# A change to a kernel

A Trainium2 kernel in raw Bass for eight cores. Each change is traced through the code before it is run; then its result is given, and at the end why.

## The inputs

From the reference program:

~~~python
kernel_name = 'mk_conv_preact_d2_conv_nchw256_r2_b7f186'
~~~

The reference program's inputs, by name, type and shape, before any split over the cores:

~~~text
x: float32 [16, 128, 56, 56]
L0_conv_ke_w: float32 [128, 16, 3, 3]
L0_conv_ke_g: float32 [128]
L0_conv_ke_b: float32 [128]
L0_conv_em1_w: float32 [64, 128, 1, 1]
L0_conv_em1_g: float32 [64]
L0_conv_em1_b: float32 [64]
L0_conv_em2_w: float32 [144, 32, 1, 1]
L0_conv_em2_bias: float32 [144]
L0_conv_gn_g: float32 [144]
L0_conv_gn_b: float32 [144]
L0_conv_c1_w: float32 [128, 64, 1, 1]
L0_conv_c1_g: float32 [128]
L0_conv_c1_b: float32 [128]
L0_conv_bn_g: float32 [128]
L0_conv_bn_b: float32 [128]
L0_conv_se1_w: float32 [64, 128, 1, 1]
L0_conv_se1_bias: float32 [64]
L0_conv_se_g: float32 [64]
L0_conv_se_b: float32 [64]
L0_conv_se2_w: float32 [256, 64, 1, 1]
L0_conv_se2_bias: float32 [256]
L1_conv_offset_w: float32 [18, 128, 3, 3]
L1_conv_offset_b: float32 [18]
L1_conv_deform_w: float32 [128, 128, 3, 3]
L1_conv_gn_gamma: float32 [128]
L1_conv_gn_beta: float32 [128]
~~~

## The kernel

This version passes the check below. Parts that the changes do not touch are left out, as marked.

~~~python
from contextlib import ExitStack
import numpy as np
import concourse.bass as bass
from concourse import mybir
from concourse.alu_op_type import AluOpType as ALU
ACT = mybir.ActivationFunctionType
F32 = mybir.dt.float32
F32R = mybir.dt.float32r
BF16 = mybir.dt.bfloat16
I32 = mybir.dt.int32
C = 128
CORES = 8
IMAGES = 2
HW = 56
PIX = HW * HW
PADW = HW + 2
TAPS = 9
ROWS = 8
CHUNKS = HW // ROWS
CPX = ROWS * HW
EPS = 1e-5
BN_SCALE = float(np.float32(1.0) / np.sqrt(np.float32(1.0 + EPS)))
HID = 64
SP = 8
KGROUPS = C // SP
REACH = 2
WIN = 11
TSTEP = WIN - 2 * (REACH + 1)
TILES = (HW - WIN) // TSTEP + 1
EDGE = WIN - REACH - 1
# ... lines 31 to 43 stand in the diff
COLS = 3
STAGED = COLS * QUARTER
KE_GROUPS = (((0,), (1, 2), (3,), (4, 5), (6,)), ((0, 1), (2,), (3, 4), (5,), (6,)))
KE_BUFFER = ((0, 1, 0, 1, 0), (1, 0, 1, 0, 1))
FIRST_ROWS = tuple(len(groups[0]) * ROWS + 1 for groups in KE_GROUPS)
SLOW_ROWS = 2
SLOW_SRC = SLOW_ROWS * HW
# ... lines 51 to 75 left out
    at = tuple(range(n)) if last else SAMPLES_AT
    return [at.index(t)] if t in at else []
SAMPLES_AT = (0, 1, 3, 4, 6, 7)
BANDS = IMAGES * TILES
def band_of(g):
    return ORDERS[g // TILES][g % TILES]
PARTS = [[range(0, TILES)]] * (BANDS - 1) + [[range(0, TILES // 2), range(TILES // 2, TILES)]]
# ... lines 83 to 88 stand in the diff
WINDOWS_AT = (0, 3, 6)
def new_chunks(order):
    need, seen = [], set()
    for s in range(TILES):
        rows = range(START[order[s]], START[order[s]] + SIZE[order[s]])
# ... lines 94 to 97 left out
NEW_CHUNKS = [new_chunks(order) for order in ORDERS]
def ring_uses():
# ... lines 100 to 105 left out
    for s in range(1, BANDS + 1):
# ... lines 107 to 114 left out
        uses[s][TAPS] += [("sample", s - 1, k) for k in pieces_at(band_of(s - 1), TAPS, s == BANDS)]
    share(BANDS, TAPS, BANDS - 1, 1, range(TAPS))
    return uses, work
def hats_at(g, t):
# ... lines 119 to 126 stand in the diff
PAIR_FIRST, PAIR_SECOND = (1, 3), (2, 4)
PAIR_ADDED = (3, 5)
# ... lines 129 to 135 stand in the diff
        out += [("ke", n, c, row) for row in range(COLS)] + [("k", n, c), ("c1", n, c), ("v", n, c)]
    if 1 <= c <= CHUNKS:
        out += [("em1", n, c - 1), ("h", n, c - 1)]
    if c >= 2:
        out += [("em2", n, c - 2)]
# ... lines 141 to 145 left out
def work_order():
    ke = lambda n, c: [("ke", n, c, row) for row in range(COLS)] + [("k", n, c)]
    c1 = lambda n, c: [("c1", n, c), ("v", n, c)]
    em1 = lambda n, c: [("em1", n, c), ("h", n, c)]
    em2 = lambda n, c: [("em2", n, c), ("w_stats", n, c)]
# ... lines 151 to 153 left out
    for c in range(CHUNKS + 2):
        turn = part_b_pieces(0, c)
        if c == 0:
# ... lines 157 to 183 stand in the diff
    for u in range(CHUNKS * TAPS):
        c, p = divmod(u, TAPS)
# ... lines 186 to 257 left out
ORDER_PLACE = {stage: i for i, stage in enumerate(ORDER_OF_WORK)}
SMALLS = ("x_mean", "w_mean", "rows", "hidden", "logits", "x1_mean", "d_mean", "far")
SMALL = {stage: i for i, stage in enumerate(stage for stage in ORDER_OF_WORK if stage[0] in SMALLS)}
ROOTS = ("x_scale", "w_scale", "x1_scale", "d_scale")
ROOT = {stage: i for i, stage in enumerate(stage for stage in ORDER_OF_WORK if stage[0] in ROOTS)}
# ... lines 263 to 268 stand in the diff
            if latest.get(b) is not None and latest[b] not in before:
                before.append(latest[b])
            latest[b] = use
            taken[b] = len(places)
        places[use] = banks, before
# ... lines 274 to 282 left out
    step = None
    for stage, *at in ORDER_OF_WORK:
# ... lines 285 to 294 left out
        elif stage == "tap":
            n, c, p = at
            u = c * TAPS + p
            if n == 0:
                take(("tap", n, u), (1, 2, 5)[u % 3])
            else:
                take(("tap", n, u), u % 4 if step is None else side(step))
        elif stage == "off" and at[2] == 0:
# ... lines 303 to 310 stand in the diff
            for i, p, taps in CONV_WORK[step][t]:
                if taps[0] == 0:
                    held.add(ring(("conv", i, p)))
                if taps[-1] == TAPS - 1:
                    b = places["conv", i, p][0][0]
# ... lines 316 to 320 left out
BANKS = bank_uses()
class Steps:
    def __init__(self, sem, per):
        self.sem, self.per = sem, per
    def value(self, image, k):
        return image * self.per + k
def build(nc, dram):
    x_d, out_d = dram["x"], dram["out"]
    ctx = ExitStack()
    with ctx:
        def sb(name, shape, dt=F32, scope=ctx):
            return scope.enter_context(nc.sbuf_tensor(name, shape, dt))
        def sem(name, per=0):
            s = ctx.enter_context(nc.semaphore(name))
            return Steps(s, per)
# ... lines 336 to 348 left out
        off_w = sb("off_w", [C, TAPS, REP])
        def_w = sb("def_w", [C, TAPS, C])
        se1_w = sb("se1_w_sb", [C, HID])
# ... lines 352 to 358 stand in the diff
        idle = sb("idle", [C, 4])
        x_0 = sb("x_0", [C, PIX])
        x_1 = sb("x_1", [C, PIX])
        k_im = sb("k_im", [C, PIX])
# ... lines 363 to 387 left out
        far = sb("far", [C, IMAGES * rounds + 2])
# ... lines 389 to 392 left out
        with ExitStack() as early:
            stage = [sb(f"stage_{i}", [STAGED, QUARTERS, n * PADW], scope=early) for i, n in enumerate(staged_rows)]
            vp_0 = sb("vp_0", [C, PADW, PADW], scope=early)
            h_0 = sb("h_0", [C, PIX], F32R, scope=early)
# ... lines 397 to 402 stand in the diff
        xp_of = xp_0, xp
        vp_of = vp_0, vp
        h_of = h_0, h_im
        k_of = d_im, k_im
# ... lines 407 to 410 left out
        R_of = R_0, y_im[:, :].bitcast(BF16)[0:OFFK, 0:PIX]
# ... lines 412 to 417 left out
        diag = y_im[:, 2 * CPX:2 * CPX + TAPS * C].rearrange("p (t c) -> p t c", t=TAPS)
        w_full = y_im[:, 2 * CPX + TAPS * C:2 * CPX + (TAPS + 3) * C].rearrange("p (t c) -> p t c", t=3)
        slow_parts = [SLOW_CHUNKS * C, TAPS * CPX, CPX, 2 * CPX]
        slow_at = [sum(slow_parts[:i]) for i in range(len(slow_parts))]
        slow_g, slow_samp, slow_x, slow_y = (fields[:, at:at + n] for at, n in zip(slow_at, slow_parts))
# ... lines 423 to 428 stand in the diff
        small = bank[7]
        pair_in = sem("pair_in")
# ... lines 431 to 433 left out
        coords_in = sem("coords_in")
# ... lines 435 to 486 left out
        off_mid = sem("off_mid", rounds)
        off_ready = sem("off_ready", rounds)
# ... lines 489 to 498 stand in the diff
        slot_mm = sem("slot_mm")
        slot_read = sem("slot_read")
# ... lines 501 to 504 left out
        slow_in = sem("slow_in")
# ... lines 506 to 529 left out
        PROD_SLOTS = CHUNKS - len(PAIR_ADDED)
# ... lines 531 to 541 left out
        def s_tap(q):
            return s_of(q // TAPS)[:, q % TAPS].rearrange("p r w -> p (r w)")
        def group(k):
            return range(WIN_TILES * k, min(WIN_TILES * (k + 1), TILES))
        def across(tiles):
            return slice(START[tiles[0]], START[tiles[-1]] + SIZE[tiles[-1]])
# ... lines 548 to 559 stand in the diff
        N_POOL = 1 + 4 * len(PADDED)
        N_VECS = 8
        AX = mybir.AxisListType.X
        def norm_small(j):
            return gs_tmp[:, j % 2, 0:3], gs_tmp[:, j % 2, 3:4]
        def of(n, i):
            first = n % IMAGES * 4 + i
# ... lines 567 to 577 left out
        def offsets_split(engine, ops, n, i, parts, rests):
            rows = len(OFF_ROUNDS[i]) * REP
            second, third, rest = parts[0:rows, 1, i, :], parts[0:rows, 2, i, :], rests[0:rows, i, :]
            engine.wait_ge(off_rest.sem, off_rest.value(n, i + 1))
            ops.tensor_copy(second, rest).then_inc(off_mid.sem, 1)
            engine.wait_ge(off_mid.sem, off_mid.value(n, i + 1))
            ops.tensor_tensor(third, rest, second, ALU.subtract).then_inc(off_ready.sem, 1)
        block = ctx.enter_context(nc.Block())
        @block.sync
        def _(sp):
            def load_x(n):
                for i, (lo, hi) in enumerate(((0, HALF * CPX), (HALF * CPX, PIX))):
                    sp.dma_start(x_of[n][:, lo:hi], x_d[n][:, lo:hi]).then_inc(x_in[n][i].sem, 16)
            def stage_image(n):
                for g, (cs, b) in enumerate(zip(KE_GROUPS[n], KE_BUFFER[n])):
                    if g < 2:
                        sp.wait_ge(xp_ready.sem, xp_ready.value(n, g + 1))
                    if g >= 2:
                        sp.wait_ge(ke_mm.sem, ke_mm.value(n, KE_GROUPS[n][g - 2][-1] + 1))
                    elif n > 0:
                        before = max(i for i, used in enumerate(KE_BUFFER[n - 1]) if used == b)
                        sp.wait_ge(ke_mm.sem, ke_mm.value(n - 1, KE_GROUPS[n - 1][before][-1] + 1))
                    size = (len(cs) * ROWS + 2) * PADW - 2
                    for i in range(QUARTERS):
                        rows = xp_of[n][i * QUARTER:(i + 1) * QUARTER].rearrange("p h w -> p (h w)")
                        for col in range(COLS):
                            at = cs[0] * ROWS * PADW + col
                            sp.dma_start(stage[b][col * QUARTER:(col + 1) * QUARTER, i, 0:size], rows[:, at:at + size]
                                         ).then_inc(staged[g].sem, 16)
            def load_coords(n):
                sp.wait_ge(r_cleared.sem, n + 1)
                sp.dma_start(R_of[n][3 * REP:OFFK, :], dram["coords"]).then_inc(coords_in.sem, 16)
            def move_offsets(n, parts, R):
                for i, cs in enumerate(OFF_ROUNDS):
                    sp.wait_ge(off_ready.sem, off_ready.value(n, i + 1))
                    for j, c in enumerate(cs):
                        for a in range(3):
                            sp.dma_start(R[a * REP:a * REP + OFFCH, c * CPX:(c + 1) * CPX], parts[j * REP:j * REP + OFFCH, a, i, :]
                                         ).then_inc(off_moved[c].sem, 16)
            def store_out(n, d, index, ends):
                at = 0
                for end in ends:
                    sp.wait_ge(y2_ready.sem, y2_ready.value(n, end))
                    sp.dma_start(out_d[index][:, at * CPX:end * CPX], d[:, at * CPX:end * CPX]).then_inc(out_stored.sem, 16)
                    at = end
            sp.dma_start(pair_avg[:], dram["pair_avg"]).then_inc(pair_in.sem, 16)
            load_x(0)
# ... lines 625 to 634 stand in the diff
            for n in range(IMAGES):
                store_out(n, d_of[n], n, OUT_PARTS[n])
            stored = 16 * sum(len(ends) for ends in OUT_PARTS)
# ... lines 638 to 644 stand in the diff
                sp.wait_ge(out_stored.sem, stored + 16 * IMAGES)
        @block.gpsimd
        def _(pool):
            pool.memset(half_neg[:], -0.5).then_inc(pool_set.sem, 1)
            for im in PADDED:
                for edge in (0, PADW - 1):
# ... lines 651 to 656 stand in the diff
                                   ).then_inc(gn_rstd.sem, 1)
            def take_wait(i):
                pool.tensor_tensor(idle[:, i % 4:i % 4 + 1], half_neg[:], half_neg[:], ALU.mult)
            def add(n, c, j):
# ... lines 661 to 667 left out
                pool.tensor_tensor(y, y, prod(n, (c * ADDS + j) % PROD_SLOTS), ALU.add).then_inc(added.sem, 1)
            def windows(g, k):
# ... lines 670 to 677 left out
                for j in range(len(group(k))):
                    last = pool.tensor_copy(
                        win[:, w % 2, j * SRC:(j + 1) * SRC].rearrange("p (r w) -> p r w", w=WIN),
                        xp1_of[d][:, y:y + WIN, x + TSTEP * j:x + TSTEP * j + WIN])
                last.then_inc(win_copied.sem, 1)
            def clear_offsets(n):
                pool.wait_ge(x1_moments_ready.sem, n + 1)
                pool.memset(R_of[n][0:3 * REP, :], 0.0).then_inc(r_cleared.sem, 1)
            def x1_first(n, i):
                pool.wait_ge(y_scaled.sem, y_scaled.value(n, i + 1))
                pool.tensor_tensor(chunk(x_of[n], i), chunk(x_of[n], i), chunk(y_of[n], i), ALU.add).then_inc(x1_part.sem, 1)
            def final_sum(n, i, d, x):
                pool.wait_ge(d_ready.sem, d_ready.value(n, i + 1))
                pool.tensor_tensor(chunk(d, i), chunk(d, i), chunk(x, i), ALU.add).then_inc(y2_ready.sem, 1)
# ... lines 692 to 714 left out
            with pool.If(pool.value_load(flag_i[0:1, 0:1], min_val=0, max_val=C) > 0):
                for m in range(IMAGES):
                    root(m, slow_root(m), GN_X1)
                    pool.wait_ge(xp1_ready.sem, xp1_ready.value(IMAGES + m + 1, 0))
                    for k in range(SLOW_GROUPS):
# ... lines 720 to 723 left out
                        pool.tensor_copy(rows3(win[:, k % 2, 0:WIN_TILES * SLOW_SRC]),
                                         xp1[:, y:y + SLOW_ROWS * WIN_TILES, 1:1 + HW]).then_inc(slow_copied.sem, 1)
# ... lines 726 to 731 left out
        def _(act):
            act.wait_ge(pool_set.sem, N_POOL)
            nc.scalar.activation(idle[:, 0:1], half_neg[:], ACT.Relu)
            def normalise_x(n):
                act.wait_ge(xp_scale.sem, n + 1)
                for rows in (slice(0, FIRST_ROWS[n]), slice(FIRST_ROWS[n], HW)):
                    nc.scalar.activation(inner(xp_of[n])[:, rows, :], rows3(x_of[n][:])[:, rows, :], ACT.Identity,
                                         scale=rstd[:, of(n, GN_X)], bias=shift[:, of(n, 0)]
                                         ).then_inc(xp_ready.sem, 1)
            def normalise_x1(n, x, to):
                act.wait_ge(xp1_scale.sem, n + 1)
                r = slice(0, NORM_ROWS)
                nc.scalar.activation(inner(to)[:, r, :], rows3(x[:])[:, r, :], ACT.Identity,
                                     scale=rstd[:, of(n, GN_X1)], bias=shift[:, of(n, 1)]
                                     ).then_inc(xp1_ready.sem, 1)
            def k_relu(n, c):
# ... lines 748 to 753 stand in the diff
            def v_scale(n, c):
                act.wait_ge(c1_mm.sem, c1_mm.value(n, c + 1))
                nc.scalar.activation(shifted(vp_of[n], 4, c), rows3(bank[BANKS["c1", n, c][0][0]][:, 0:CPX]), ACT.Identity,
                                     scale=bns[:, 1:2], bias=vec("c1_b")).then_inc(v_ready.sem, 1)
            def h_relu(n, c):
# ... lines 759 to 764 left out
                nc.scalar.activation(h_full[:, u % 2, :], z[HID:C], ACT.Relu, scale=bns[HID:C, 2:3],
                                     bias=vec("em1_b")[HID:C]).then_inc(h_read.sem, 1)
            def y_relu(n, c):
                act.wait_ge(added.sem, added.value(n, (c + 1) * ADDS))
                nc.scalar.activation(chunk(y_of[n], c), chunk(y_of[n], c), ACT.Relu, scale=bns[:, 3:4],
                                     bias=vec("bn_b"), accum_out=sums[:, 1, n, c:c + 1]).then_inc(y_ready.sem, 1)
            def y_scale(n, i):
                if i == 0:
                    act.wait_ge(att_chain.sem, att_chain.value(n + 1, 0))
                nc.scalar.activation(chunk(y_of[n], i), chunk(y_of[n], i), ACT.Copy, scale=att[:, 0:1]).then_inc(y_scaled.sem, 1)
            def offsets_first(n, i, place, parts):
                rows = len(OFF_ROUNDS[i]) * REP
                act.wait_ge(off_mm.sem, off_mm.value(n, i + 1))
                nc.scalar.activation(parts[0:rows, 0, i, :], place[0:rows, 0:CPX], ACT.Identity,
                                     bias=vec("offset_b", rows)).then_inc(off_hi.sem, 1)
            def read_sample(i, k):
# ... lines 781 to 784 left out
                src = bank[BANKS["sample", i, k][0][0]][:, 0:nt * n]
                to = field_of(i)[:, t0:t0 + nt, :, across(tiles)]
                if len(tiles) == 1:
                    to = to.rearrange("p t r w -> p (t r) w")
                    src = src.rearrange("p (q w) -> p q w", w=SIZE[tiles[0]])
# ... lines 790 to 796 stand in the diff
                act.wait_ge(slot_mm.sem, SLOT["conv", i, p] + 1)
# ... lines 798 to 825 stand in the diff
                act.wait_ge(logit_ready.sem, n + 1)
                nc.scalar.activation(att[:, 4:6], att[:, 2:4], ACT.Exp).then_inc(exp_ready.sem, 1)
            def finish(n, i, d):
                act.wait_ge(d_scale.sem, n + 1)
                nc.scalar.activation(chunk(d, i), chunk(d, i), ACT.Relu, scale=shift[:, of(n, 2)], bias=shift[:, of(n, 3)]
# ... lines 831 to 855 left out
            with act.If(act.value_load(flag_i[0:1, 0:1], min_val=0, max_val=C) > 0):
                act.wait_ge(late_in.sem, N_LATE)
                for m in range(IMAGES):
# ... lines 859 to 861 left out
                    for c in range(CHUNKS):
                        for t in range(TAPS):
# ... lines 864 to 868 left out
                            nc.scalar.activation(slow_x[0:SLOW_SRC], slow_x[0:SLOW_SRC], ACT.Relu, scale=-1.0,
                                                 bias=1.0).then_inc(slow_hx.sem, 1)
                            for u in range(SLOW_CHUNKS):
                                if u >= 2:
                                    act.wait_ge(slow_s.sem, r * SLOW_CHUNKS + u - 1)
                                nc.scalar.activation(slow_y[0:SLOW_SRC, u % 2, :], bank[1][0:SLOW_SRC, 0:CPX], ACT.Abs,
                                                     bias=slow_bias[:, u:u + 1]).then_inc(slow_ay.sem, 1)
# ... lines 876 to 884 left out
        def _(dve):
# ... lines 886 to 1035 left out
            def x1_sum(n, i):
# ... lines 1037 to 1042 left out
                if i >= 2:
                    c = i - 2
                    dve.wait_ge(x1_ready.sem, x1_ready.value(n, c + 1))
                    last = nc.vector.bn_stats(st[:, c, :], chunk(x, c))
# ... lines 1047 to 1056 left out
            def normalise_x1(n, x, to):
                dve.wait_ge(xp1_scale.sem, n + 1)
                r = slice(NORM_ROWS, HW)
                nc.vector.tensor_scalar(inner(to)[:, r, :], rows3(x[:])[:, r, :], rstd[:, of(n, GN_X1)], shift[:, of(n, 1)],
                                        ALU.mult, ALU.add).then_inc(xp1_ready.sem, 1)
            def offsets_rest(n, i, place, parts, rests):
                rows = len(OFF_ROUNDS[i]) * REP
                dve.wait_ge(off_hi.sem, off_hi.value(n, i + 1))
                nc.vector.scalar_tensor_tensor(rests[0:rows, i, :], place[0:rows, 0:CPX], vec("offset_b", rows), parts[0:rows, 0, i, :],
                                               ALU.add, ALU.subtract).then_inc(off_rest.sem, 1)
            def offsets_reach(n, i, parts):
                rows = len(OFF_ROUNDS[i]) * REP
# ... lines 1069 to 1071 left out
            def far_most():
# ... lines 1073 to 1075 left out
                nc.vector.tensor_scalar(far[:, n + 1:n + 2], far[:, n:n + 1], float(REACH), None, ALU.is_ge
                                        ).then_inc(far_ready.sem, 1)
            def far_flag():
                i = SMALL["far",]
                dve.wait_ge(small_mm.sem, i + 1)
# ... lines 1081 to 1097 stand in the diff
                place = bank[BANKS["sources", w][0][0]]
                dve.wait_ge(win_mm.sem, w + 1)
                if g:
                    dve.wait_ge(slot_mm.sem, SLOT["sample", g - 1, last_piece(band_of(g - 1), tiles[-1])] + 1)
                nc.vector.tensor_copy(gT[:, tiles[0]:tiles[-1] + 1, :], place[0:SRC, 0:len(tiles) * C].rearrange(
                    "p (j c) -> p j c", c=C)).then_inc(win_read.sem, 1)
            def band_stats(g):
                d, s = divmod(g, TILES)
                b = band_of(g)
                dve.wait_ge(slot_read.sem, SLOT["conv", g, len(PARTS[g]) - 1] + 1)
# ... lines 1108 to 1117 stand in the diff
                    band_stats(g - 3)
                if g == BANDS and t == TAPS:
                    band_stats(g - 2)
                    band_stats(g - 1)
            def d_moments(n):
                dve.wait_ge(d_stats.sem, (n + 1) * TILES)
                moments(chain(d_chain, n), std[:], MV_D, d_moments_ready)
            def d_norm(n, i, j):
# ... lines 1126 to 1131 left out
                nc.vector.tensor_tensor(shift[:, of(n, 3)], vec("gn_beta"), tmp, ALU.subtract).then_inc(d_scale.sem, 1)
            def final_sum(n, i):
                d = d_of[n]
                dve.wait_ge(d_ready.sem, d_ready.value(n, i + 1))
                nc.vector.tensor_tensor(chunk(d, i), chunk(d, i), chunk(x_of[n], i), ALU.add).then_inc(y2_ready.sem, 1)
# ... lines 1137 to 1162 left out
            with dve.If(dve.value_load(flag_i[0:1, 0:1], min_val=0, max_val=C) > 0):
                for m in range(IMAGES):
# ... lines 1165 to 1177 left out
                    for c in range(CHUNKS):
                        for t in range(TAPS):
                            r = (m * CHUNKS + c) * TAPS + t
                            dve.wait_ge(slow_hx.sem, r + 1)
                            for u in range(SLOW_CHUNKS):
                                dve.wait_ge(slow_ay.sem, r * SLOW_CHUNKS + u + 1)
                                ay = slow_y[0:SLOW_SRC, u % 2, :]
                                nc.vector.tensor_scalar(ay, ay, 1.0, -1.0, ALU.min, ALU.add).then_inc(slow_uy.sem, 1)
# ... lines 1186 to 1192 left out
                        nc.vector.bn_stats(std[:, c, :], bank[5][:, 0:CPX]).then_inc(slow_stats.sem, 1)
# ... lines 1194 to 1197 left out
        def _(pe):
            mm = nc.tensor.matmul
            def bank_free(*use):
                for kind, *at in BANKS[use][1]:
                    if kind in SMALLS:
                        pe.wait_ge(small_read.sem, SMALL[(kind, *at)] + 1)
                    elif kind == "ke":
                        pe.wait_ge(k_ready.sem, k_ready.value(at[0], at[1] + 1))
                    elif kind == "c1":
                        pe.wait_ge(v_ready.sem, v_ready.value(at[0], at[1] + 1))
                    elif kind == "em1":
                        pe.wait_ge(h_read.sem, h_read.value(at[0], at[1] + 1))
                    elif kind == "em2":
                        pe.wait_ge(em2_read.sem, em2_read.value(at[0], at[1] + 1))
                    elif kind == "tap":
                        pe.wait_ge(prod_ready.sem, prod_ready.value(at[0], at[1] + 1))
                    elif kind == "off":
# ... lines 1215 to 1220 stand in the diff
                        pe.wait_ge(slot_read.sem, SLOT[(kind, *at)] + 1)
            def keep_clock(times, chunks=0):
# ... lines 1223 to 1226 left out
            def group_mean(kind, ready, image):
                pe.wait_ge(ready.sem, image + 1)
                mm(small[:, 0:3], pair_avg[:], mv[:, kind, :], start=True, stop=True).then_inc(small_mm.sem, 1)
            def kernel_mean(n):
                pe.wait_ge(w_moments_ready.sem, n + 1)
                mm(small[:, 0:3], gsel[:], mvw[:], start=True, stop=False)
                mm(small[:, 0:3], gsel[last_tap], mvw2, start=False, stop=True).then_inc(small_mm.sem, 1)
            def kernel_rows(n, part):
                pe.wait_ge(diag_ready.sem, diag_ready.value(n, part + 1))
                mm(small[:, 0:3 * C], ones[:], diag[:, 3 * part:3 * part + 3, :].rearrange("p t c -> p (t c)"), start=True, stop=True
                   ).then_inc(small_mm.sem, 1)
            def ke(n, c, row):
                if row == 0:
                    bank_free("ke", n, c)
                g = next(i for i, cs in enumerate(KE_GROUPS[n]) if c in cs)
                if row == 0:
                    pe.wait_ge(staged[g].sem, staged[g].value(n + 1, 0))
                top = (c - KE_GROUPS[n][g][0]) * ROWS + row
                place = bank[BANKS["ke", n, c][0][0]]
                for i in range(QUARTERS):
                    seen = stage[KE_BUFFER[n][g]][:, i, :].rearrange("p (h w) -> p h w", w=PADW)[:, top:top + ROWS, 0:HW]
                    last = mm(place[i * QUARTER:(i + 1) * QUARTER, 0:CPX], ke_w[:, i, row, :], seen,
                              start=row == 0, stop=row == COLS - 1)
                if row == COLS - 1:
                    last.then_inc(ke_mm.sem, 1)
            def c1(n, c):
                bank_free("c1", n, c)
                pe.wait_ge(xp_ready.sem, xp_ready.value(n + 1, 0))
                mm(bank[BANKS["c1", n, c][0][0]][:, 0:CPX], c1_w[:], shifted(xp_of[n], 4, c), start=True, stop=True
                   ).then_inc(c1_mm.sem, 1)
            def em1(n, c):
                bank_free("em1", n, c)
                pe.wait_ge(k_ready.sem, k_ready.value(n, c + 1))
                o = bank[BANKS["em1", n, c][0][0]][:, 0:CPX]
                mm(o, em1_w[:, 0, :], shifted(xp_of[n], 4, c), start=True, stop=False)
                mm(o, em1_w[:, 1, :], chunk(k_of[n], c), start=False, stop=True).then_inc(em1_mm.sem, 1)
            def em2(n, c):
# ... lines 1264 to 1270 left out
            def tap(n, c, p):
# ... lines 1272 to 1278 left out
                mm(place, inv_lo[:, TAP_ORDER[p], :], chunk(h_of[n], c), start=False, stop=True).then_inc(we_mm.sem, 1)
            def attention_hidden(n):
                pe.wait_ge(gap_ready.sem, n + 1)
                mm(small[0:HID, 0:1], se1_w[:], gap[:, 2:3], start=True, stop=True).then_inc(small_mm.sem, 1)
            def attention_logits(n):
                pe.wait_ge(t_ready.sem, n + 1)
                mm(small[:, 0:1], se2_w[:, 0, :], se_t[:, 1:2], start=True, stop=True)
                mm(small[:, 1:2], se2_w[:, 1, :], se_t[:, 1:2], start=True, stop=True).then_inc(small_mm.sem, 1)
            def offsets(n, i, t, x, place):
                if i == 0 and t == 0:
                    pe.wait_ge(xp1_ready.sem, xp1_ready.value(n + 1, 0))
                for j, c in enumerate(OFF_ROUNDS[i]):
                    last = mm(place[j * REP:(j + 1) * REP, 0:CPX], off_w[:, t, :], shifted(x, t, c),
                              start=t == 0, stop=t == TAPS - 1)
                if t == TAPS - 1:
                    last.then_inc(off_mm.sem, 1)
# ... lines 1295 to 1298 left out
            def samples(i, k):
# ... lines 1300 to 1304 left out
                for u, j in enumerate(tiles):
                    last = mm(bank[BANKS["sample", i, k][0][0]][:, u * n:(u + 1) * n], gT[:, j, :],
                              s_of(i)[:, t0:t0 + nt, :, across((j,))], start=True, stop=True)
                last.then_inc(slot_mm.sem, 1)
            def convolution(i, p, taps):
                cols, n = part_of(i, p)
                if taps[0] == 0:
                    bank_free("conv", i, p)
                    done = SLOT["sample", i, last_piece(band_of(i), PARTS[i][p][-1])]
                    pe.wait_ge(slot_read.sem, done + 1)
                for t in taps:
                    last = mm(bank[BANKS["conv", i, p][0][0]][:, 0:n], def_w[:, t, :], field_of(i)[:, t, :, cols],
                              start=t == 0, stop=t == TAPS - 1)
                if taps[-1] == TAPS - 1:
                    last.then_inc(slot_mm.sem, 1)
            def transposes(g, k):
                w = WIN_GROUPS * g + k
                bank_free("sources", w)
                pe.wait_ge(win_copied.sem, w + 1)
                place = bank[BANKS["sources", w][0][0]]
                for j in range(len(group(k))):
# ... lines 1326 to 1348 stand in the diff
                for share in CONV_WORK[g][t]:
                    convolution(*share)
                if g < BANDS and t in WIN_AT:
                    transposes(g, WIN_AT.index(t))
# ... lines 1353 to 1358 left out
            for stage_name, *at in ORDER_OF_WORK:
# ... lines 1360 to 1369 left out
                elif stage_name == "off":
                    n, i, t = at
                    if t == 0:
                        bank_free("off", n, i)
                    offsets(n, i, t, xp1_of[n], bank[BANKS["off", n, i][0][0]])
                elif stage_name in stages:
# ... lines 1376 to 1382 stand in the diff
                for m in range(IMAGES):
                    pe.wait_ge(small_read.sem, slow_small(m))
# ... lines 1385 to 1388 left out
                    for k in range(SLOW_GROUPS):
# ... lines 1390 to 1392 left out
                        for u in range(WIN_TILES):
                            last = nc.tensor.transpose(bank[6][0:SLOW_SRC, C * u:C * (u + 1)],
                                                       win[:, k % 2, SLOW_SRC * u:SLOW_SRC * (u + 1)], ident[:])
                        last.then_inc(slow_win.sem, 1)
                    for c in range(CHUNKS):
                        for t in range(TAPS):
                            r = (m * CHUNKS + c) * TAPS + t
                            pe.wait_ge(slow_win_read.sem, (m + 1) * SLOW_GROUPS)
# ... lines 1401 to 1407 stand in the diff
                                pe.wait_ge(slow_s.sem, r * SLOW_CHUNKS + u + 1)
                                mm(bank[4][:, 0:CPX], slow_g[:, u, :], slow_S[:, u % 2, :], start=u == 0,
                                   stop=u == SLOW_CHUNKS - 1).then_inc(slow_mm.sem, 1)
                            pe.wait_ge(slow_ev.sem, r + 1)
                        for t in range(TAPS):
                            last = mm(bank[5][:, 0:CPX], def_w[:, t, :], slow_samp[:, t, 0:CPX], start=t == 0, stop=t == TAPS - 1)
                        last.then_inc(slow_conv.sem, 1)
# ... lines 1415 to 1418 left out
def layouts(a):
# ... lines 1420 to 1425 left out
    for o in range(C):
        g = o // per
        first = g * per % QUARTER
# ... lines 1429 to 1431 left out
    em1 = np.zeros((C, 2, HID), f)
    em2 = np.zeros((HID, TAPS, KGROUPS), f)
# ... lines 1434 to 1453 left out
    given = {"offset_b": ob, "em2_bias_a": kb[:C], "em2_bias_b": kb[C:], "se2_bias0": a["se2_bias"][0::2],
             "se2_bias1": a["se2_bias"][1::2], "em1_g": np.tile(a["em1_g"], 2), "em1_b": np.tile(a["em1_b"], 2)}
# ... lines 1456 to 1463 left out
def constants():
    f = np.float32
    bf = mybir.dt.np(BF16)
# ... lines 1467 to 1477 left out
    def selection(rows, sy, sx):
        s = np.zeros((OFFK, AXES, TAPS, len(sy)), f)
        for a, src in enumerate((sy, sx)):
            for t in range(TAPS):
                for p in range(3):
                    s[p * REP + a * TAPS + t, a, t] = 1.0
# ... lines 1484 to 1491 stand in the diff
    return d
def kernel(**inputs):
# ... lines 1494 to 1502 left out
    dram = {n: nc.dram_tensor(f"in_{n}", v.shape, mybir.dt.from_np(v.dtype), kind="ExternalInput").ap()
            for n, v in shapes.items()}
    dram["out"] = nc.dram_tensor("out", (IMAGES, C, PIX), F32, kind="ExternalOutput").ap()
# ... lines 1506 to 1509 left out
~~~

## The check

Each version is built for the chip and then run in the instruction-level simulator with its race detector on. The run must end, and the outputs must be finite and agree with the reference within bounds. A version can fail by a data race, a semaphore race, a deadlock, NaN or inf, wrong values, a read of memory that it has not written, or a refusal by the build. The simulator fills memory that was never written with NaN and refuses most reads of bytes that still belong to an earlier tile.

## Change 1, to the kernel above

~~~diff
--- before.py
+++ after.py
@@ -31,13 +31,18 @@
 SRC = WIN * WIN
 START = [0] + [EDGE + TSTEP * i for i in range(TILES - 2)] + [HW - EDGE]
 SIZE = [EDGE] + [TSTEP] * (TILES - 2) + [EDGE]
-ORDERS = (list(range(TILES)), [1, 2, 0, *range(3, TILES - 2), TILES - 1, TILES - 2])
+ORDERS = ([*range(TILES - 4), TILES - 1, *range(TILES - 4, TILES - 1)], [1, 2, 0, *range(3, TILES - 2), TILES - 1, TILES - 2])
 FIELDS = 3
 AXES = 2
 OFFCH = AXES * TAPS
 REP = 32
 CROWS = 5
 OFFK = 3 * REP + CROWS
+HAT_TAPS = 5
+HAT_GROUPS = -(-TAPS // HAT_TAPS)
+HAT_ONE = HAT_TAPS * WIN
+HAT_LOW = 64
+HAT_ROWS = HAT_LOW + HAT_ONE
 OFF_ROUNDS = ((0, 1, 2, 3), (4, 5, 6))
 QUARTER = 32
 QUARTERS = C // QUARTER
@@ -83,6 +88,7 @@
 LAST_AT = (6, 7, 8)
 LAST_TAPS = TAPS // len(LAST_AT)
 STATS_AT = 1
+HATS_AT = (2, 5)
 WIN_AT = (4, 7, TAPS)
 def window_read_at(g):
     return WIN_AT if g < CHUNKS - EARLY else (5, 8, TAPS)
@@ -119,8 +125,11 @@
     if g == BANDS or t == TAPS:
         return []
     q = g * TAPS + t
-    first = [q] if q % (TILES * TAPS) == 0 else []
-    return first + ([q + 1] if (q + 1) % (TILES * TAPS) else [])
+    first = [("dist", g, a) for a in range(AXES)] + [("hats", q)] if q % (TILES * TAPS) == 0 else []
+    ahead = [("hats", q + 1)] if (q + 1) % (TILES * TAPS) else []
+    if t in HATS_AT and (g + 1) % TILES:
+        ahead += [("dist", g + 1, HATS_AT.index(t))]
+    return first + ahead
 RING, CONV_WORK = ring_uses()
 SLOT = {use: i for i, use in enumerate(use for step in RING for at in step for use in at)}
 TAP_ORDER = (0, 5, 6, 7, 8, 1, 2, 3, 4)
@@ -129,7 +138,6 @@
 ADDS = TAPS - 1 - len(PAIR_FIRST)
 EARLY = 3
 FINISH = CHUNKS
-ACT_CUTS = CHUNKS - EARLY
 def part_b_pieces(n, c):
     out = []
     if c < CHUNKS:
@@ -157,27 +165,20 @@
             turn += [*em1(0, 0), ("keep_clock", 8)]
         elif c == 1:
             turn = [stage for stage in turn if stage[0] not in ("em1", "h")] + [("x_norm", 1)]
-        if c == CHUNKS:
-            k = ke(1, 0)
-            turn = [*em1(0, c - 1), k[0], ("em2", 0, c - 2), ("h_low", 0, c - 1), ("w_stats", 0, c - 2), k[1]]
-        elif c > CHUNKS:
-            turn += k[2:]
         out += turn
-    k = ke(1, 1)
-    out += [("w_moments", 0), ("w_mean", 0), k[0], ("w_var", 0), ("w_scale", 0), ("diag", 0, 0), k[1], ("diag", 0, 1)]
-    out += [("rows", 0, 0), ("weights", 0, 0), k[2], k[3], ("diag", 0, 2), ("rows", 0, 1), ("weights", 0, 1), *c1(1, 0)]
-    out += [("rows", 0, 2), ("weights", 0, 2), *c1(1, 1), *em1(1, 0), ("h_low", 1, 0)]
+    out += [("w_moments", 0), ("w_mean", 0), ("w_var", 0), ("w_scale", 0), ("diag", 0, 0), ("rows", 0, 0), ("diag", 0, 1)]
+    out += [("weights", 0, 0), ("rows", 0, 1), ("diag", 0, 2), ("weights", 0, 1), ("rows", 0, 2), ("weights", 0, 2)]
     rest = []
-    for s in range(2, CHUNKS + 2):
-        conv = s < CHUNKS
+    for s in range(CHUNKS + 2):
+        conv, mixed = s < CHUNKS, 1 <= s <= CHUNKS
         rest += ke(1, s)[:1] if conv else []
         rest += [("w_stats", 1, s - 3)] if s >= 3 else []
         rest += ke(1, s)[1:2] if conv else []
-        rest += em1(1, s - 1) if s <= CHUNKS else []
+        rest += em1(1, s - 1) if mixed else []
         rest += ke(1, s)[2:] if conv else []
-        rest += [("h_low", 1, s - 1)] if s <= CHUNKS else []
+        rest += [("h_low", 1, s - 1)] if mixed else []
         rest += c1(1, s) if conv else []
-        rest += [("em2", 1, s - 2)]
+        rest += [("em2", 1, s - 2)] if s >= 2 else []
     cost = {"ke": 4, "em1": 4, "c1": 2, "em2": 2}
     total = sum(cost.get(stage[0], 0) for stage in rest)
     spent = 0
@@ -263,6 +264,7 @@
 def bank_uses():
     places, latest, taken, held = {}, {}, {}, set()
     beside_deform = [0]
+    beside_hats = [0]
     def take(use, *banks):
         before = []
         for b in banks:
@@ -303,8 +305,9 @@
             take(("off", *at[:2]), 4 + at[1] if at[0] == 0 else 7)
         elif stage == "step":
             step, t = at
-            for q in hats_at(step, t):
-                take(("hats", q), 2 * (q % 2), 2 * (q % 2) + 1)
+            for use in hats_at(step, t):
+                take(use, 2 * (beside_hats[0] % 2), 2 * (beside_hats[0] % 2) + 1)
+                beside_hats[0] += 1
             for use in RING[step][t]:
                 if use[0] == "sample":
                     ring(use)
@@ -352,7 +355,8 @@
         se2_w = sb("se2_w_sb", [HID, 2, C])
         vecs = sb("vecs", [C, len(VECS)])
         gn3 = sb("gn3", [C, 3, TAPS])
-        sel = sb("sel", [OFFK, OFFCH, SRC], BF16)
+        far_w = sb("far_w", [OFFK, AXES, HAT_GROUPS, HAT_ROWS], BF16)
+        hat_w = sb("hat_w", [HAT_ROWS, AXES, HAT_TAPS, SRC], F32R)
         slow_bias = sb("slow_bias", [SLOW_SRC, SLOW_CHUNKS])
         bns = sb("bns", [C, 6])
         half_neg = sb("half_neg", [C, 1])
@@ -397,6 +401,7 @@
             xp_0 = sb("xp_0", [C, PADW, PADW], scope=early)
         fields = sb("fields", [C, s_edge + (FIELDS - 1) * s_mid])
         R_0 = sb("R_0", [OFFK, PIX], BF16)
+        far_of = [sb(f"far_{i}", [HAT_ROWS, AXES, HAT_GROUPS, rows * HW], F32R) for i, rows in enumerate((EDGE, TSTEP))]
         gT = sb("gT", [SRC, TILES, C])
         win = sb("win", [C, 2, WIN_TILES * SRC])
         x_of = x_0, x_1
@@ -423,6 +428,7 @@
         slow_g = slow_g[0:SLOW_SRC].rearrange("p (u c) -> p u c", c=C)
         slow_samp = slow_samp.rearrange("p (t q) -> p t q", t=TAPS)
         slow_y = slow_y.rearrange("p (a q) -> p a q", a=2)
+        slow_sel = k_im[0:OFFK, 0:OFFCH * SLOW_SRC // 2].bitcast(BF16).rearrange("p (t s) -> p t s", t=OFFCH)
         slow_S = gT[0:SLOW_SRC].rearrange("p j c -> p (j c)")[:, 0:2 * CPX].rearrange("p (a q) -> p a q", a=2)
         pair = [ctx.enter_context(nc.psum_tensor(f"pair{i}", [C, 2, 512], F32)) for i in range(4)]
         bank = [pair[i // 2][:, i % 2, :] for i in range(8)]
@@ -489,10 +495,14 @@
         off_moved = [sem(f"off_moved_{c}", 16 * 3) for c in range(CHUNKS)]
         far_part = sem("far_part")
         bc_mm = sem("bc_mm")
-        ax_ready = sem("ax_ready")
+        far_mm = sem("far_mm")
+        far_hi = sem("far_hi")
+        far_first = sem("far_first")
+        far_low = sem("far_low")
+        hat_w_in = sem("hat_w_in")
+        hat_w_set = sem("hat_w_set")
         hx_ready = sem("hx_ready")
         p_ready = sem("p_ready")
-        s_ready = sem("s_ready")
         win_copied = sem("win_copied")
         win_mm = sem("win_mm")
         win_read = sem("win_read")
@@ -548,12 +558,15 @@
         def part_of(i, p):
             tiles = PARTS[i][p]
             return across(tiles), SIZE[band_of(i)] * sum(SIZE[j] for j in tiles)
+        def far_hats(g):
+            assert g % 2 == 0 or SIZE[band_of(g)] == TSTEP
+            return far_of[g % 2][:, :, :, 0:columns(g)]
         def columns(g):
             return SIZE[band_of(g)] * HW
         LOADS = [(vecs[:], "vecs"), (ke_w[:], "ke_w"), (c1_w[:], "c1_w"), (em1_w[:], "em1_w"), (em2_w[:], "em2_w"),
                  (gn3[:], "gn3"), (gsel[:], "gsel"), (ident[:], "ident"), (ones[:], "ones"),
                  (se1_w[:], "se1_w"), (se2_w[:], "se2_w"), (off_w[:], "off_w"), (def_w[:], "def_w"),
-                 (sel[:], "sel"), (slow_bias[:], "slow_bias")]
+                 (far_w[:], "far_w"), (slow_bias[:], "slow_bias")]
         EARLY_LOADS = 11
         N_CONST, N_LATE = 16 * EARLY_LOADS, 16 * (len(LOADS) - EARLY_LOADS)
         PADDED = (xp_0, vp_0, xp, vp, xp1)
@@ -625,10 +638,11 @@
             for tile, name in LOADS[:EARLY_LOADS]:
                 sp.dma_start(tile, dram[name]).then_inc(consts_in.sem, 16)
             load_x(1)
+            sp.dma_start(k_im[0:HAT_ROWS, 0:AXES * HAT_TAPS * SRC], dram["hat_w"]).then_inc(hat_w_in.sem, 16)
             stage_image(0)
+            stage_image(1)
             for tile, name in LOADS[EARLY_LOADS:]:
                 sp.dma_start(tile, dram[name]).then_inc(late_in.sem, 16)
-            stage_image(1)
             for n in range(IMAGES):
                 load_coords(n)
                 move_offsets(n, parts_of[n], R_of[n])
@@ -638,7 +652,7 @@
             sp.wait_ge(out_stored.sem, stored)
             sp.wait_ge(flag_set.sem, 1)
             with sp.If(sp.value_load(flag_i[0:1, 0:1], min_val=0, max_val=C) > 0):
-                sp.dma_start(sel[:, :, 0:SLOW_SRC], dram["slow_sel"]).then_inc(slow_in.sem, 16)
+                sp.dma_start(slow_sel, dram["slow_sel"]).then_inc(slow_in.sem, 16)
                 for m in range(IMAGES):
                     move_offsets(IMAGES + m, parts_of[0], R_of[0])
                     store_out(IMAGES + m, d_im, m, (FINISH,))
@@ -651,6 +665,9 @@
                     pool.memset(im[:, edge, :], 0.0).then_inc(pool_set.sem, 1)
                     pool.memset(im[:, 1:HW + 1, edge:edge + 1], 0.0).then_inc(pool_set.sem, 1)
             pool.wait_ge(pool_set.sem, N_POOL)
+            pool.wait_ge(hat_w_in.sem, 16)
+            pool.tensor_copy(hat_w[:].rearrange("p a t s -> p (a t s)"), k_im[0:HAT_ROWS, 0:AXES * HAT_TAPS * SRC]
+                             ).then_inc(hat_w_set.sem, 1)
             def root(n, i, kind):
                 pool.wait_ge(gn_var.sem, i + 1)
                 pool.tensor_tensor(rstd[:, of(n, kind)], var[:, of(n, kind)], half_neg[:], ALU.pow
@@ -748,6 +765,8 @@
                 if n == 0 and c == 0:
                     act.wait_ge(consts_in.sem, N_CONST)
                     act.wait_ge(vecs_set.sem, N_VECS)
+                if n == 1 and c == 0:
+                    act.wait_ge(hat_w_set.sem, 1)
                 act.wait_ge(ke_mm.sem, ke_mm.value(n, c + 1))
                 nc.scalar.activation(chunk(k_of[n], c), bank[BANKS["ke", n, c][0][0]][:, 0:CPX], ACT.Relu, scale=bns[:, 0:1],
                                      bias=vec("ke_b"), accum_out=sums[:, 0, n, c:c + 1]).then_inc(k_ready.sem, 1)
@@ -790,7 +809,7 @@
                 else:
                     to = to.rearrange("p t r (j w) -> p j (t r) w", j=len(tiles))
                     src = src.rearrange("p (j q w) -> p j q w", j=len(tiles), w=SIZE[tiles[0]])
-                nc.scalar.activation(to, src, ACT.Copy, scale=1.0 if i < ACT_CUTS else -1.0).then_inc(slot_read.sem, 1)
+                nc.scalar.activation(to, src, ACT.Copy, scale=-1.0).then_inc(slot_read.sem, 1)
             def read_conv(i, p):
                 b = band_of(i)
                 cols, n = part_of(i, p)
@@ -798,28 +817,26 @@
                 nc.scalar.activation(rows3(d_of[i // TILES])[:, START[b]:START[b] + SIZE[b], cols],
                                      bank[BANKS["conv", i, p][0][0]][:, 0:n].rearrange("p (r w) -> p r w", r=SIZE[b]),
                                      ACT.Copy).then_inc(slot_read.sem, 1)
-            def distances(q):
+            def distances(g, a):
+                act.wait_ge(far_mm.sem, g * AXES + a + 1)
+                both = pair[BANKS["dist", g, a][0][0] // 2][0:HAT_ROWS, :, 0:columns(g)]
+                nc.scalar.activation(far_hats(g)[:, a], both, ACT.Abs).then_inc(far_hi.sem, 1)
+                act.wait_ge(far_hi.sem, g * AXES + a + 1)
+                nc.scalar.activation(both[HAT_LOW:HAT_ROWS], both[HAT_LOW:HAT_ROWS], ACT.Abs).then_inc(far_first.sem, 1)
+            def hat_x(q):
                 act.wait_ge(bc_mm.sem, q + 1)
-                both = pair[q % 2][0:SRC, :, 0:columns(q // TAPS)]
-                nc.scalar.activation(both, both, ACT.Abs).then_inc(ax_ready.sem, 1)
-            def hat_x(q):
-                act.wait_ge(ax_ready.sem, q + 1)
-                nc.scalar.activation(s_tap(q), bank[2 * (q % 2)][0:SRC, 0:columns(q // TAPS)], ACT.Relu, scale=-1.0, bias=1.0
+                nc.scalar.activation(s_tap(q), bank[BANKS["hats", q][0][0]][0:SRC, 0:columns(q // TAPS)], ACT.Relu, scale=-1.0
                                      ).then_inc(hx_ready.sem, 1)
-            def cut(q):
-                act.wait_ge(p_ready.sem, q + 1)
-                nc.scalar.activation(s_tap(q), s_tap(q), ACT.Relu, scale=-1.0).then_inc(s_ready.sem, 1)
             def step(g, t):
-                q = g * TAPS + t
-                made = hats_at(g, t)
-                if made and made[0] == q:
-                    distances(made.pop(0))
+                far = [use[1:] for use in hats_at(g, t) if use[0] == "dist"]
+                if g < BANDS and t < TAPS and (g * TAPS + t) % (TILES * TAPS) == 0:
+                    for use in far:
+                        distances(*use)
+                    far = []
                 if g < BANDS and t < TAPS:
-                    hat_x(q)
-                for ahead in made:
-                    distances(ahead)
-                if g < ACT_CUTS and t:
-                    cut(q - 1)
+                    hat_x(g * TAPS + t)
+                for use in far:
+                    distances(*use)
                 for kind, i, k in RING[g][t]:
                     (read_sample if kind == "sample" else read_conv)(i, k)
             def exponentials(n):
@@ -1081,17 +1098,17 @@
                 nc.vector.tensor_copy(flag_f[:], small[0:1, 0:1]).then_inc(small_read.sem, 1)
                 dve.wait_ge(small_read.sem, i + 1)
                 nc.vector.tensor_copy(flag_i[:], flag_f[:]).then_inc(flag_set.sem, 1)
+            def distances_low(g, a):
+                dve.wait_ge(far_first.sem, g * AXES + a + 1)
+                first = BANKS["dist", g, a][0][0]
+                low = far_hats(g)[HAT_LOW:HAT_ROWS, a]
+                nc.vector.tensor_tensor(low, pair[first // 2][HAT_LOW:HAT_ROWS, :, 0:columns(g)], low, ALU.subtract
+                                        ).then_inc(far_low.sem, 1)
             def product(q):
                 to = s_tap(q)
                 dve.wait_ge(hx_ready.sem, q + 1)
-                nc.vector.scalar_tensor_tensor(to, bank[2 * (q % 2) + 1][0:SRC, 0:columns(q // TAPS)], -1.0, to,
-                                               ALU.add, ALU.mult).then_inc(p_ready.sem, 1)
-            def cut(q):
-                to = s_tap(q)
-                if q == ACT_CUTS * TAPS:
-                    dve.wait_ge(s_ready.sem, q)
-                dve.wait_ge(p_ready.sem, q + 1)
-                nc.vector.tensor_scalar(to, to, 0.0, None, ALU.min).then_inc(s_ready.sem, 1)
+                nc.vector.scalar_tensor_tensor(to, bank[BANKS["hats", q][0][1]][0:SRC, 0:columns(q // TAPS)], 0.0, to,
+                                               ALU.min, ALU.mult).then_inc(p_ready.sem, 1)
             def sources(g, k):
                 w = WIN_GROUPS * g + k
                 tiles = group(k)
@@ -1108,10 +1125,15 @@
                 nc.vector.bn_stats(std[:, s, :], d_of[d][:, START[b] * HW:(START[b] + SIZE[b]) * HW]).then_inc(d_stats.sem, 1)
             def step(g, t):
                 q = g * TAPS + t
+                far = [use[1:] for use in hats_at(g, t) if use[0] == "dist"]
+                if g < BANDS and t < TAPS and q % (TILES * TAPS) == 0:
+                    for use in far:
+                        distances_low(*use)
+                    far = []
                 if g < BANDS and t < TAPS:
                     product(q)
-                if ACT_CUTS <= g < BANDS and t:
-                    cut(q - 1)
+                for use in far:
+                    distances_low(*use)
                 if g < BANDS and t in window_read_at(g):
                     sources(g, window_read_at(g).index(t))
                 if t == STATS_AT and g >= 3:
@@ -1215,6 +1237,8 @@
                         pe.wait_ge(off_rest.sem, off_rest.value(at[0], at[1] + 1))
                     elif kind == "hats":
                         pe.wait_ge(p_ready.sem, at[0] + 1)
+                    elif kind == "dist":
+                        pe.wait_ge(far_low.sem, at[0] * AXES + at[1] + 1)
                     elif kind == "sources":
                         pe.wait_ge(win_read.sem, at[0] + 1)
                     else:
@@ -1326,23 +1350,34 @@
                     last = nc.tensor.transpose(place[0:SRC, C * j:C * (j + 1)], win[:, w % 2, SRC * j:SRC * (j + 1)],
                                                ident[:])
                 last.then_inc(win_mm.sem, 1)
+            def distances(g, a):
+                d, s = divmod(g, TILES)
+                at, n = START[band_of(g)] * HW, columns(g)
+                bank_free("dist", g, a)
+                if g == 0 and a == 0:
+                    pe.wait_ge(hat_w_set.sem, 1)
+                if s == 0:
+                    pe.wait_ge(coords_in.sem, 16 * (d + 1))
+                for c in NEW_CHUNKS[d][s]:
+                    pe.wait_ge(off_moved[c].sem, off_moved[c].value(d + 1, 0))
+                first = BANKS["dist", g, a][0][0]
+                for k in range(HAT_GROUPS):
+                    last = mm(pair[first // 2][0:HAT_ROWS, k, 0:n], far_w[:, a, k, :], R_of[d][:, at:at + n], start=True, stop=True)
+                last.then_inc(far_mm.sem, 1)
+            def hats(q):
+                g, t = divmod(q, TAPS)
+                bank_free("hats", q)
+                if t == 0:
+                    pe.wait_ge(far_low.sem, (g + 1) * AXES)
+                for a in reversed(range(AXES)):
+                    got = mm(bank[BANKS["hats", q][0][1 - a]][0:SRC, 0:columns(g)], hat_w[:, a, t % HAT_TAPS, :],
+                             far_hats(g)[:, a, t // HAT_TAPS], start=True, stop=True)
+                got.then_inc(bc_mm.sem, 1)
             def step(g, t):
-                for q in hats_at(g, t):
-                    d, s = divmod(q // TAPS, TILES)
-                    tap_q, at = q % TAPS, START[band_of(q // TAPS)] * HW
-                    bank_free("hats", q)
-                    if tap_q == 0 and s == 0:
-                        pe.wait_ge(coords_in.sem, 16 * (d + 1))
-                    if tap_q == 0:
-                        for c in NEW_CHUNKS[d][s]:
-                            pe.wait_ge(off_moved[c].sem, off_moved[c].value(d + 1, 0))
-                    n = columns(q // TAPS)
-                    for a in range(AXES):
-                        got = mm(bank[2 * (q % 2) + 1 - a][0:SRC, 0:n], sel[:, a * TAPS + tap_q, :], R_of[d][:, at:at + n],
-                                 start=True, stop=True)
-                    got.then_inc(bc_mm.sem, 1)
+                for use in hats_at(g, t):
+                    (distances if use[0] == "dist" else hats)(*use[1:])
                 if g and t == 0:
-                    pe.wait_ge(s_ready.sem, g * TAPS)
+                    pe.wait_ge(p_ready.sem, g * TAPS)
                 for kind, i, k in RING[g][t]:
                     if kind == "sample":
                         samples(i, k)
@@ -1376,7 +1411,7 @@
                     stages[stage_name](*at)
             pe.wait_ge(flag_set.sem, 1)
             with pe.If(pe.value_load(flag_i[0:1, 0:1], min_val=0, max_val=C) > 0):
-                pe.wait_ge(s_ready.sem, BANDS * TAPS)
+                pe.wait_ge(p_ready.sem, BANDS * TAPS)
                 pe.wait_ge(slot_read.sem, len(SLOT))
                 pe.wait_ge(win_read.sem, BANDS * WIN_GROUPS)
                 pe.wait_ge(slow_in.sem, 16)
@@ -1401,7 +1436,7 @@
                             for moved in off_moved:
                                 pe.wait_ge(moved.sem, moved.value(IMAGES + m + 1, 0))
                             for a in range(AXES):
-                                last = mm(bank[1 - a][0:SLOW_SRC, 0:CPX], sel[:, a * TAPS + t, 0:SLOW_SRC],
+                                last = mm(bank[1 - a][0:SLOW_SRC, 0:CPX], slow_sel[:, a * TAPS + t, :],
                                           chunk(R_0, c, OFFK), start=True, stop=True)
                             last.then_inc(slow_bc.sem, 1)
                             for u in range(SLOW_CHUNKS):
@@ -1484,8 +1519,22 @@
                 s[3 * REP, a, t] = (t // 3 if a == 0 else t % 3) - 1 - src
                 s[3 * REP + rows + a, a, t] = 1.0
         return s.reshape(OFFK, OFFCH, len(sy)).astype(bf)
+    far_w = np.zeros((OFFK, AXES, HAT_GROUPS, HAT_ROWS), f)
+    hat_w = np.zeros((HAT_ROWS, AXES, HAT_TAPS, SRC), f)
     p = np.arange(SRC)
-    d["sel"] = selection(1, p // WIN, p % WIN)
+    for a, at in enumerate((p // WIN, p % WIN)):
+        for t in range(TAPS):
+            group, k = divmod(t, HAT_TAPS)
+            for first in (0, HAT_LOW):
+                rows = slice(first + k * WIN, first + (k + 1) * WIN)
+                far_w[[part * REP + a * TAPS + t for part in range(3)], a, group, rows] = 1.0
+                far_w[3 * REP, a, group, rows] = (t // 3 if a == 0 else t % 3) - 1 - np.arange(WIN)
+                far_w[3 * REP + 1 + a, a, group, rows] = 1.0
+                hat_w[first + k * WIN + at, a, k, p] = 1.0
+    far_w[3 * REP, :, :, HAT_ONE] = 1.0
+    hat_w[HAT_ONE] = -1.0
+    d["far_w"] = far_w.astype(bf)
+    d["hat_w"] = hat_w.reshape(HAT_ROWS, -1)
     p = np.arange(SLOW_SRC)
     d["slow_sel"] = selection(3, p // HW, p % HW)
     d["slow_bias"] = np.tile(-SLOW_ROWS * np.arange(SLOW_CHUNKS, dtype=f), (SLOW_SRC, 1))
~~~

### Trace

1. The diff, in order:
   - `ORDERS[0]` becomes 0..5, 9, 6, 7, 8. `HAT_*` and `HATS_AT` are new, and `hats_at` now returns `dist` and `hats` uses.
   - The work order moves all of image 1's `ke` work after image 0's weights.
   - `bank_uses` alternates bank pairs (0,1) and (2,3) over both kinds.
   - `sel` gives way to `far_w` and `hat_w`. `far_of` is new beside `fields`. `slow_sel` is a view of `k_im`.
   - Semaphores `ax_ready` and `s_ready` go; `far_mm`, `far_hi`, `far_first`, `far_low`, `hat_w_in` and `hat_w_set` come.
   - SP loads `hat_w` through `k_im` and stages image 1 before the late loads. Pool copies `hat_w`.
   - ACT, DVE and PE get distance functions, the `cut` functions go, and the sample scale is always -1. The constants are new.

2. Sizes. TSTEP = 11-6 = 5, TILES = 10, EDGE = 8. Edge bands have 448 columns, others 280. HAT_GROUPS = 2, HAT_ONE = 55, HAT_ROWS = 119. Does an edge band meet the smaller `far_1` (280)? Image 0 has band 0 at g=0 and band 9 at g=6. Image 1 has band 0 at g=12 and band 9 at g=18. All are even, so the assert holds. They are also multiples of 3, and `fields` has one edge-sized part and two smaller ones; the old g=9 was also a multiple of 3. A rotation by 2 or by 3 therefore gives each edge band the first part.

3. Does the new order ask for offsets too soon? Band 9 at g=6 needs chunk 6. Band 5 (rows 28..32) already needs chunk 4 at g=5, from the same second round. `distances` walks `NEW_CHUNKS[d][s]` and waits on each `off_moved[c]`. The waits follow the order.

4. Arithmetic. `far_w` sums three offset parts, the tap position minus source index, and the local coordinate. Row 55 takes only the constant-one row of R. The constants are small integers, exact in bf16. ACT writes Abs of all 119 rows as F32R. Rows 64..118 then become |x| minus that rounded value, on DVE. `hat_w` adds high and low rows with 1 and row 55 with -1, giving |dist|-1. Rows 56..63 have zero weights in `far_w`, hence finite zeros. `hat_x` gives relu(1-|dx|); `product` gives min(|dy|-1,0) times it, negative; `scale=-1.0` restores the sign. The axes match: `[1 - a]` puts a=1 in the first bank, which ACT reads. Group 1 uses k=0..3, set also by t=0..3 with the same positions.

5. Bank pairs by hand: D(0,0) pair 0, D(0,1) pair 1, H0 pair 0, H1 pair 1; t=1 H2 pair 0; t=2 H3 pair 1, D(1,0) pair 0; t=3 H4 pair 1. Does PE at H4, waiting for `p_ready` 4 (H3), block what H3 needs? Its product needs `hat_x(3)`, issued by ACT at t=3 after t=2's distances and ring reads. Those need only PE work of t=2, already issued. D(1,0) waits `p_ready` 3, and `product(2)` precedes `distances_low(1,0)` on DVE. H0 waits `far_low` 2, met by the first step's distances, which precede `hat_x(0)` on ACT and `product(0)` on DVE. At g=10, H90 waits for 22, again fed first. At the end, g=19 issues no further `dist`. No cycle appears.

6. Races in the distance chain. ACT waits `far_mm` g*2+a+1, writes `far_hats`, waits `far_hi` to the same count, rewrites PSUM rows 64..118, and increments `far_first`. DVE waits that and increments `far_low`; PE's `bank_free` for `dist` waits `far_low`. So DVE's read follows both ACT accesses, and no same-bank overlap exists inside one pair. In `hats`, ACT reads one bank and DVE the other, after `hx_ready`. Each of the four counters has one producing engine in order.

7. Is `far_of` overwritten while matmuls read it? D(g+1) goes to the buffer of g-1. All hats of g-1 are issued before step g, t=2, and the Trainium skill's TensorE page states that MATMULs complete in program order, so `far_mm` covers them.

8. Samples waited for `s_ready`; now `p_ready` g*9 at t=0. `product(9g-1)` runs at step g-1, t=8, and is the final write of S. S reuse: samples issued at t=9 are read by ACT before its next `hat_x`, so their matmuls have finished.

9. `k_im` staging: 1210 columns cross chunks 0..2. The DMA raises `hat_w_in`, Pool waits 16 and copies; `k_relu(1,0)` waits `hat_w_set` before its first write, and later chunks follow on ACT. PE waits `hat_w_set` before D(0,0). The slow view holds 18*112 bf16 in 1008 words and is loaded only after `out_stored`.

10. Overlays. `far_of` takes 7168+4480 = 11648 bytes and pushes `gT` and `win` further over the released early tiles, possibly onto `h_0` and `xp_0`. Is someone still reading those? Their matmuls belong to image 0's conv and taps, which precede its x1, `xp1_ready`, the windows and every distance. `stage` lies under `fields`; image 1's `ke` is spread over image 0's taps, before the step that writes fields. Outside that region growth is 952+4840-4356 = 1436 bytes. The total cannot be formed from the printed lines.

11. Work order and SP. Late loads now follow `stage_image(1)`, whose last group needs `ke(1,4)`. Late tensors serve offsets, distances, convolution and the slow path, after image 0's taps. The spreading of `rest` is partly left out, but it is metered by `total` over those taps. In image 0's last turns, `part_b_pieces` supplies em1, h and em2; its tail is left out, as for earlier turns. Image 1's s=0..8 loop gives each `ke`, `c1`, `em1` and `em2` once.

12. Operand legality. `distances_low` has one PSUM and one SBUF input, both from partition 64. ACT's slice starts at 64 with 55 partitions. The Pool copy touches SBUF only. Matmuls output 280 or 448 columns within one bank. F32R operands are written as F32R by ACT, DVE and Pool. A 121-column F32R stationary operand is new; the Trainium skill states no evenness rule.

13. Forecast: no fault follows from the printed lines. The riskiest access is ACT's rewrite of `far_of` against hat matmuls two bands earlier, closed by `act.wait_ge(far_mm.sem, g * AXES + a + 1)`. Residual risk lies in SBUF space, the F32R operand form and omitted lines. A pass is expected.

Verdict before the run: it passes the check (chance of passing: 77 in 100).

### Result

The version passed the check. It also gave the right result on a Trainium2 chip.

## Why change 1 passed

A near version failed with a data race:

~~~text
RaceCondition: Single-core race (core 0)
WRITE(pair0) without proper synchronization with prior op READ(pair0) which is Activation instruction #82, but this WRITE is only synchronized with Activation instructions through #78.
Prior Instruction I-1248 : ACT Activation wait:S[far_mm]>=1 out=[dt.float32r@far_0_set:[[1792, 119], [1, 896]]] in=[dt.float32@pair0_set:[[1024, 119], [512, 2], [1, 448]], 0, 1, 0] func=ActivationFunctionType.Abs 
Current Instruction I-1249 : ACT Activation out=[dt.float32@pair0_set+65536:[[1024, 55], [512, 2], [1, 448]]] in=[dt.float32@pair0_set+65536:[[1024, 55], [512, 2], [1, 448]], 0, 1, 0] func=ActivationFunctionType.Abs  update:S[far_first]++1
~~~

From that version to this one:

~~~diff
--- before.py
+++ after.py
@@ -497,4 +497,5 @@
         bc_mm = sem("bc_mm")
         far_mm = sem("far_mm")
+        far_hi = sem("far_hi")
         far_first = sem("far_first")
         far_low = sem("far_low")
@@ -820,5 +821,6 @@
                 act.wait_ge(far_mm.sem, g * AXES + a + 1)
                 both = pair[BANKS["dist", g, a][0][0] // 2][0:HAT_ROWS, :, 0:columns(g)]
-                nc.scalar.activation(far_hats(g)[:, a], both, ACT.Abs)
+                nc.scalar.activation(far_hats(g)[:, a], both, ACT.Abs).then_inc(far_hi.sem, 1)
+                act.wait_ge(far_hi.sem, g * AXES + a + 1)
                 nc.scalar.activation(both[HAT_LOW:HAT_ROWS], both[HAT_LOW:HAT_ROWS], ACT.Abs).then_inc(far_first.sem, 1)
             def hat_x(q):
~~~

The place most easily broken is the pair of ACT instructions in `distances`. The first reads all 119 rows of `both` in PSUM and writes `far_hats(g)[:, a]`; the second rewrites rows 64..118 of the same PSUM bytes in place. Both sit on one engine, but the message shows that the checker does not take issue order on ACT as completion. In the near version the first Abs raised no semaphore, so I-1249's write of `pair0_set+65536` had nothing tying it to I-1248's read of `pair0_set`. It was synchronized only through Activation #78, while the read is #82.

Here the first Abs carries `.then_inc(far_hi.sem, 1)` and `act.wait_ge(far_hi.sem, g * AXES + a + 1)` stands before the rewrite. The count is exact: each call adds one, and calls run in g, a order, so the first waits for 1, D(0,1) for 2, D(1,0) for 3. The first write of `far_hats` passes on to DVE through `far_first`, and to PE through `far_low`.

The deciding rule, that dependent accesses on ACT need synchronization beyond issue order, comes from the message. The Trainium skill's PSUM page calls the queue strict FIFO.

The trace in hindsight. Step 6 decided it: it walked `far_mm`, `far_hi`, the PSUM rewrite, `far_first` and `far_low` in order. It did not say what the `far_hi` wait prevents, and step 13 named the reuse of `far_of` as the riskiest access instead of this in-place rewrite.

Step 7 holds: the look-ahead for D(g+1,0) is at step g, t=2, and the last hats of g-1, the reused buffer's band, are issued at step g-1, t=7, which is before it.

Steps 10 and 11 rested on left-out lines for the space total, overlays and order. The result settles for the checker the SBUF space, the 121-column F32R operand and the work order; the right result on the chip supports them there.

To carry over. When a change adds an in-place rewrite of PSUM right after another instruction on the same engine reads those bytes, check that a wait that covers the read, or an explicit drain, stands before the rewrite.
